# A change to a kernel

A Trainium2 kernel in raw Bass. Each change is traced through the code before it is run; then its result is given, and at the end why.

## The inputs

From the reference program:

~~~python
kernel_name = 'mk_conv_seq_d4_conv_nhwc96_r2_2deded'
~~~

The reference program's inputs, by name, type and shape:

~~~text
x: float32 [8, 64, 64, 48]
L0_conv_w_qkv: float32 [48, 144]
L0_conv_b_qkv: float32 [144]
L0_conv_w_ln: float32 [48, 48]
L0_conv_b_ln: float32 [48]
L0_conv_bn_gamma: float32 [48]
L0_conv_bn_beta: float32 [48]
L0_conv_bn_mean: float32 [48]
L0_conv_bn_var: float32 [48]
L0_conv_w1: float32 [1, 1, 96, 96]
L0_conv_b1: float32 [96]
L0_conv_w2: float32 [3, 3, 96, 96]
L0_conv_b2: float32 [96]
L0_conv_w3: float32 [1, 1, 96, 48]
L0_conv_b3: float32 [48]
L1_conv_dw_kernel: float32 [3, 3, 1, 48]
L1_conv_dw_bias: float32 [48]
L1_conv_pw_kernel: float32 [1, 1, 48, 48]
L1_conv_pw_bias: float32 [48]
L1_conv_gamma: float32 [48]
L1_conv_beta: float32 [48]
L1_conv_moving_mean: float32 [48]
L1_conv_moving_var: float32 [48]
L2_conv_Wr: float32 [48, 4]
L2_conv_br: float32 [4]
L2_conv_Wpw: float32 [4, 48, 192]
L2_conv_bpw: float32 [4, 192]
L2_conv_Wdw: float32 [4, 3, 3, 192]
L2_conv_bdw: float32 [4, 192]
L2_conv_Wpwl: float32 [4, 192, 48]
L2_conv_bpwl: float32 [4, 48]
L2_conv_g1: float32 [192]
L2_conv_b1: float32 [192]
L2_conv_m1: float32 [192]
L2_conv_v1: float32 [192]
L2_conv_g2: float32 [192]
L2_conv_b2: float32 [192]
L2_conv_m2: float32 [192]
L2_conv_v2: float32 [192]
L2_conv_g3: float32 [48]
L2_conv_b3: float32 [48]
L2_conv_m3: float32 [48]
L2_conv_v3: float32 [48]
L3_conv_dw_kernel: float32 [3, 3, 1, 48]
L3_conv_dw_bias: float32 [48]
L3_conv_pw_kernel: float32 [1, 1, 48, 48]
L3_conv_pw_bias: float32 [48]
L3_conv_gamma: float32 [48]
L3_conv_beta: float32 [48]
L3_conv_moving_mean: float32 [48]
L3_conv_moving_var: float32 [48]
~~~

## The kernel

This version passes the check below. Parts that the changes do not touch are left out, as marked.

~~~python
from contextlib import ExitStack
import concourse.bass as bass
from concourse import mybir
F32 = mybir.dt.float32
F32R = mybir.dt.float32r
ALU = mybir.AluOpType
ACT = mybir.ActivationFunctionType
AX = mybir.AxisListType
IMAGES, H, W, C = 8, 64, 64, 48
C2 = 2 * C
TOKENS = H * W
PAIRS = H // 2
HALF = TOKENS // 2
STEP = 2
RUN = PAIRS // STEP
EXPERTS = 4
# ... lines 17 to 19 left out
TAPS = 9
WP = W + 2
BANK = 512
# ... lines 23 to 29 stand in the diff
BN_EPS = 1e-3
SLOPE = 0.2
# ... lines 32 to 41 left out
Y_ALL = Y_B3 + 1
E_BOTTOM, E_OTHER, E_ALL = M1, M1 + M2, M1 + 3 * M2
SPARE = ODD_AT - C
APART = C2 - 2 * SPARE
# ... lines 46 to 52 stand in the diff
    def __init__(self, banks, readers, first_free=False):
        assert len(readers) % 2 == 0
        self.banks, self.readers, self.first_free = banks, readers, first_free
    def bank(self, k):
        return self.banks[k % 2]
    def take(self, pe, image, k):
        sem, each, nth = self.readers[k - 2]
        if k >= 2:
            pe.wait_ge(sem, image * each + nth)
        elif not self.first_free and (not isinstance(image, int) or image > 0):
            pe.wait_ge(sem, image * each)
        return self.banks[k % 2]
# ... lines 65 to 68 left out
        self.engine, self.image, self.k = engine, image, 0
# ... lines 70 to 75 left out
def columns(ap, offset, dims):
    return bass.AP(ap.tensor, ap.offset + offset, [list(ap.ap[0])] + [list(d) for d in dims])
# ... lines 78 to 80 left out
def conv_chain_kernel(nc, a, out):
    ctx = ExitStack()
    with ctx:
        def sb(name, shape, dt=F32):
            return ctx.enter_context(nc.sbuf_tensor(name, shape, dt))
# ... lines 86 to 89 left out
        col0 = sb("col0", [P2, Z_ROWS])
# ... lines 91 to 97 stand in the diff
        invm, shiftm = sb("invm", [128, 2, 2]), sb("shiftm", [128, 2, 2])
        inv0 = sb("inv0", [C + 1, 1])
# ... lines 100 to 106 stand in the diff
        b2s = sb("b2s", [C2, 1])
        wt_h, wt_l = ({n: sb(f"wt_{part}{n}", [128, 5, P2], F32R) for n in (L1, L3)} for part in "hl")
        conv_bias = sb("conv_bias", [P2, 2])
        wpw = sb("wpw", [C2, EXPERTS, M])
        wr, br = sb("wr", [P2, EXPERTS]), sb("br", [128, EXPERTS])
# ... lines 112 to 136 stand in the diff
        y1_h, y1_h_again = (y1_parts[0:C2, part, :, :] for part in range(2))
        y2 = [t[0:C2, 0:2, :].rearrange("p a n -> p (a n)") for t in (xq, y1)]
# ... lines 139 to 146 left out
        dwa = sb("dwa", [128, H, W])
        dwb = sb("dwb", [128, PAIRS, W])
# ... lines 149 to 154 stand in the diff
        def scratch(partitions, width):
            at = scratch_used[0]
# ... lines 157 to 160 left out
        wqkv, wln, w1a, w1b = scratch(C + 1, 3 * C), scratch(C, C), scratch(C, C2), scratch(C2 + 1, C2)
        bn_fold = scratch(C + 1, P2 + 1)
        wv_t, p1, p1b = scratch(C, C + 1), scratch(C, C2 + 1), scratch(C, C2 + 1)
# ... lines 164 to 171 left out
        banks = [ctx.enter_context(nc.psum_tensor(f"bank{n}", [128, BANK], F32)) for n in range(8)]
# ... lines 173 to 175 left out
        cleared, masks_ready = sem("cleared"), sem("masks_ready")
        prep_pe, prep_dve, prep_act = (sem(n) for n in ("prep_pe", "prep_dve", "prep_act"))
        x_loaded = sem("x_loaded")
        xt_done, qk_done, g_done, m2_done, xqt_done = (sem(n) for n in ("xt_done", "qk_done", "g_done", "m2_done", "xqt_done"))
        conv1_done, conv2_done, w3_done, l1_done = (sem(n) for n in ("conv1_done", "conv2_done", "w3_done", "l1_done"))
        rw_done, expand_done, project_done, l3_done, outt_done = (sem(n) for n in ("rw_done", "expand_done", "project_done", "l3_done", "outt_done"))
        xcm_ready, squared, q4_ready, root_q, root_k = (sem(n) for n in ("xcm_ready", "squared", "q4_ready", "root_q", "root_k"))
        norm_q, norm_k = sem("norm_q"), sem("norm_k")
        u_ready, q_scaled, k_scaled = sem("u_ready"), sem("q_scaled"), sem("k_scaled")
        gs_ready, gt_done = sem("gs_ready"), sem("gt_done")
        gt_ready, w1_ready = sem("gt_ready"), sem("w1_ready")
        xq_ready, y1_slope, y1_max, y1h_ready, y1l_ready, y1l_last = (
            sem(n) for n in ("xq_ready", "y1_slope", "y1_max", "y1h_ready", "y1l_ready", "y1l_last"))
# ... lines 189 to 192 left out
        tap1_ready, edge_cleared, y1l_edges = sem("tap1_ready"), sem("edge_cleared"), sem("y1l_edges")
        apart_copied, shifts_copied = ([sem(f"{n}_copied{p}") for p in range(PIECES)] for n in ("apart", "shifts"))
        diag_ready, taps_done = sem("diag_ready"), sem("taps_done")
        h1b_ready, h1a_ready, h2_ready = (sem(n) for n in ("h1b_ready", "h1a_ready", "h2_ready"))
        v3_ready, ah3_ready, al3_ready = (sem(n) for n in ("v3_ready", "ah3_ready", "al3_ready"))
        sync_waits = sem("sync_waits")
        outc_ready, ot_ready, stored = sem("outc_ready"), sem("ot_ready"), sem("stored")
        attn_chain, attn2_chain = Chain(sem("attn_chain"), 7), Chain(sem("attn2_chain"), 2)
        weight_chain = Chain(sem("weight_chain"), 11)
        rk_ready, mean_sum, pc_ready = sem("rk_ready"), sem("mean_sum"), sem("pc_ready")
        project_weight_chain = Chain(sem("project_weight_chain"), 4)
        tap_step, x2_read = sem("tap_step"), sem("x2_read")
        one_placed, xt_loaded = sem("one_placed"), sem("xt_loaded")
        A_XT, A_QK, A_G, A_M2, A_XQ = 0, 4, 8, 9, 10
# ... lines 207 to 213 stand in the diff
                      + [(rwz_ready, 1, 1), (h1b_ready, 6, 2)]
                      + [(h1b_ready, 6, n + 3) for n in range(4)] + [(h1a_ready, 8, n + 1) for n in range(8)])
# ... lines 216 to 228 stand in the diff
        OTHER_UNITS = PAIRS // UNIT_ROWS
# ... lines 230 to 261 left out
        LAST = IMAGES - 1
# ... lines 263 to 265 left out
        tok_flat = tok[:, :, :, :].rearrange("p i b c -> p (i b c)")
        tap_diag = tok_flat[:, 0:TAPS * 128]
        dyn_last = tok_flat[:, TAPS * 128:TAPS * 128 + Y_ALL]
# ... lines 269 to 274 stand in the diff
            return ot_apart if image is LAST - 1 else ot
# ... lines 276 to 309 left out
        for par in range(2):
# ... lines 311 to 325 left out
        for r0, rows, src in ((U_BPW, EXPERTS, a["L2_conv_bpw"]), (U_BDW, EXPERTS, a["L2_conv_bdw"]),
                              (U_WDW, EXPERTS * TAPS, a["L2_conv_Wdw"].rearrange("e h w m -> (e h w) m"))):
            load(tab192[r0:r0 + rows, :], src)
        cleared_tiles = [w1b, tab96, w3p, pw[L1], pw[L3], wr]
        def y1_tokens(k):
            return y1[:, k % Y1_BUFFERS, :].rearrange("p (j w) -> p j w", w=W)
# ... lines 332 to 339 stand in the diff
            if not isinstance(value, int) or value > 0:
                engine.wait_ge(semaphore, value)
# ... lines 342 to 348 stand in the diff
            for n, tile in enumerate(cleared_tiles):
                nc.vector.memset(tile[:], 0.0).then_inc(cleared, 1)
            steps = [0]
            def step(instruction, name=None):
                instruction.then_inc(prep_dve, 1)
                steps[0] += 1
                dve.wait_ge(prep_dve, steps[0])
                if name is not None:
                    marks[name] = steps[0]
            step(nc.vector.memset(inv0[:], 1.0))
# ... lines 359 to 367 stand in the diff
                step(nc.vector.tensor_tensor(inv, inv, gamma, ALU.mult))
                step(nc.vector.tensor_tensor(shift, inv, mean, ALU.mult))
                step(nc.vector.tensor_tensor(shift, beta, shift, ALU.subtract))
            dve.wait_ge(prep_pe, 1)
# ... lines 372 to 379 left out
            for at in (C, P2):
# ... lines 381 to 387 stand in the diff
            step(nc.vector.tensor_reduce(qk_mean[:, :], qk, axis=AX.X, op=ALU.add))
# ... lines 389 to 391 left out
            dve.wait_ge(prep_pe, 4)
            step(nc.vector.tensor_copy(p1[:, 0:C], banks[4][0:C, 0:C]))
            step(nc.vector.tensor_copy(p1[:, C:C + 1], banks[4][0:C, C:C + 1]))
            step(nc.vector.tensor_copy(p1b[:, C:C2], banks[4][0:C, 0:C]))
# ... lines 396 to 402 stand in the diff
                w2_src = w2_f.rearrange("p (t o) -> p t o", t=TAPS)
# ... lines 404 to 420 left out
                step(nc.vector.tensor_copy(colm[:, :, :], banks[6][:, 0:2 * 64].rearrange("p (c u) -> p c u", c=2)[:, :, 0:U_ROWS]), "columns")
# ... lines 422 to 471 left out
                step(nc.vector.memset(h1a[:, :, 0:WP:WP - 1], 0.0))
# ... lines 473 to 488 stand in the diff
            def norms_of_q(image):
                dve.wait_ge(q4_ready, image + 1)
# ... lines 491 to 496 left out
            def norms_end(image):
                attn2_chain.begin(dve, image)
# ... lines 499 to 506 stand in the diff
                dve.wait_ge(g_done, 2 * image + 2)
                for at in (0, ODD_AT):
# ... lines 509 to 528 stand in the diff
                    chosen = range(done, done + steps_at[place])[steps]
# ... lines 530 to 563 left out
            def h1b_rows(f, n):
                par, g = n % 2, n // 2
                r0 = 1 + 2 * ROWS * g + par
                dve.wait_ge(expand_done, 13 * f + n + 2)
                nc.vector.tensor_scalar(h1b[:, r0:r0 + 2 * ROWS - 1:2, 1:W + 1],
                                        ring_b.bank(B_E + n)[:, :].rearrange("p (j w) -> p j w", w=W),
                                        dyn_of(f)[:, Y_B1 + 1:Y_B1 + 2], 0.0, ALU.add, ALU.max).then_inc(h1b_ready, 1)
            def conv1_out(image, f):
                if image is not None:
                    after(dve, l3_done, PCHUNKS * (image - 1))
# ... lines 574 to 587 stand in the diff
                    dve.wait_ge(y1_max, CHUNKS * image + CHUNKS)
                    dve.wait_ge(y1h_ready, CHUNKS * image + CHUNKS)
                    nc.vector.tensor_tensor(y1_view(y1_l, CHUNKS - 1), y1_tokens(CHUNKS - 1),
                                            y1_view(y1_h, CHUNKS - 1).bitcast(F32), ALU.subtract).then_inc(y1l_last, 1)
# ... lines 592 to 633 left out
            def mean_out(f):
# ... lines 635 to 637 left out
                nc.vector.scalar_tensor_tensor(out=mean_b[:, :], in0=ones[0:P2, :], scalar=mean[:, 0:1], in1=ones[0:P2, :],
                                               op0=ALU.mult, op1=ALU.mult).then_inc(mean_ready, 1)
            def route(f):
                dve.wait_ge(rw_done, f + 1)
                nc.vector.scalar_tensor_tensor(out=rwz[:, :], in0=ring_b.bank(B_RW)[:, 0:EXPERTS], scalar=1.0 / TOKENS, in1=br[:, :],
                                               op0=ALU.mult, op1=ALU.add).then_inc(rwz_ready, 1)
            def mix(chain, dst, src):
                chain(nc.vector.tensor_scalar(dst, src[:, 0, :], rw[0:dst.shape[0], 0:1], None, ALU.mult))
                for e in range(1, EXPERTS):
                    chain(nc.vector.scalar_tensor_tensor(out=dst, in0=src[:, e, :], scalar=rw[0:dst.shape[0], e:e + 1],
                                                         in1=dst, op0=ALU.mult, op1=ALU.add))
# ... lines 649 to 654 stand in the diff
                mix(weight_chain, wk[:, :], wpw[:, :, :])
# ... lines 656 to 660 left out
# ... lines 661 to 670 stand in the diff
                        .then_inc(pc_ready, 1)
            def iteration(f, attn, back):
# ... lines 673 to 679 stand in the diff
# ... lines 680 to 714 left out
                else:
# ... lines 716 to 722 stand in the diff
                    sums_out(attn)
# ... lines 724 to 728 left out
                conv1_weights(attn)
# ... lines 730 to 736 stand in the diff
# ... lines 737 to 761 left out
                for n in range(1, 4):
# ... lines 763 to 769 stand in the diff
# ... lines 770 to 798 left out
        def x_rows(image):
# ... lines 800 to 810 stand in the diff
            below, above = slice(r0 + 2, r0 + rows + 2), slice(r0, r0 + rows)
            here, behind = slice(r0, r0 + rows), slice(r0 + 1, r0 + rows + 1)
            own, dst = a_parts[n][:, :, :, :].bitcast(F32), b_parts.bitcast(F32)
            for to, frm in ((own[C:ODD_AT, :, behind, :], own[0:SPARE, :, below, :]),
# ... lines 815 to 817 left out
                to, frm = (t.rearrange("p a h w -> p a (h w)") for t in (to, frm))
                sp.dma_start(to, frm).then_inc(b_copied[n][m], 16)
            for to, frm in ((dst[APART:APART + rest, :, here, :], own[2 * SPARE:C, :, below, :]),
                            (dst[APART + rest:128, :, here, :], own[ODD_AT:P2, :, above, :])):
                to, frm = (t.rearrange("p a h w -> p a (h w)") for t in (to, frm))
# ... lines 823 to 855 left out
        def store(sp, image, chunks=range(4), steps=range(STEP)):
# ... lines 857 to 865 left out
        def beside_l1(sp, f, quarters):
            for m in quarters:
                chunks = min(m + 2, PCHUNKS)
                wait(sp, ah1_ready, PCHUNKS * f + chunks)
                wait(sp, al1_ready, PCHUNKS * f + chunks)
                wait(sp, conv2_done, CHUNKS * f + m + 2)
                copy_beside(sp, L1, m)
        def beside_l3(sp, b, l1_images, quarters=range(PCHUNKS)):
# ... lines 874 to 880 left out
        def _(sp):
# ... lines 882 to 896 left out
            for n in (L1, L3):
                for src, tile in zip(wt_beside[n], (wt_h[n], wt_l[n])):
                    dst = tile[:, :, :].bitcast(F32)
                    rest = C - 2 * SPARE
                    for to, frm in ((dst[C:ODD_AT, 0:3, :], src[0:SPARE, :, :]), (dst[P2:128, 0:3, :], src[SPARE:2 * SPARE, :, :]),
# ... lines 902 to 904 left out
                        sp.dma_start(to, frm).then_inc(wt_placed, 16)
# ... lines 906 to 913 stand in the diff
# ... lines 914 to 932 left out
            sp.wait_ge(stored, 16 * STORES * (IMAGES + 1))
        @block.gpsimd
        def _(pool):
            nc.gpsimd.memset(ident[:, :], 0.0).then_inc(masks_ready, 1)
            nc.gpsimd.memset(gram_mask[:, :], 0.0).then_inc(masks_ready, 1)
# ... lines 938 to 945 stand in the diff
                    pool.wait_ge(y1h_ready, CHUNKS * image + k + 1)
                    pool.wait_ge(y1_max, CHUNKS * image + k + 1)
# ... lines 948 to 960 left out
        def _(pe):
            def transpose_x(image, chunks):
                for n in chunks:
                    if n == 0:
                        pe.wait_ge(xt_loaded, 16 * XT_LOADS * (image + 1))
                        after(pe, one_placed, image)
# ... lines 967 to 977 stand in the diff
            nc.tensor.matmul(banks[2][0:P2 + 1, 0:3 * C], bn_fold[:, :], wqkv[:, :], start=True, stop=True).then_inc(prep_pe, 1)
            nc.tensor.matmul(banks[3][0:C, 0:C + 1], wqkv[:, 2 * C:3 * C], bn_fold[:, ODD_AT:], start=True, stop=True).then_inc(prep_pe, 1)
# ... lines 980 to 982 left out
            nc.tensor.matmul(banks[4][0:C, 0:C + 1], wln[:, :], wv_t[:, :], start=True, stop=True).then_inc(prep_pe, 1)
# ... lines 984 to 994 stand in the diff
                    nc.tensor.matmul(banks[6][half * M2:(half + 1) * M2, 64:64 + U_ROWS], tab192[:, M1:M],
                                     ident[0:U_ROWS, 0:U_ROWS], start=True, stop=True).then_inc(prep_pe, 1)
            def prepare_biases():
                pe.wait_ge(prep_dve, marks["columns"])
                for n, (layer, t) in enumerate(((L1, T_DWB1), (L3, T_DWB3))):
                    nc.tensor.matmul(banks[7][0:P2, 64 + n:65 + n], pw[layer][0:C, :], col96[0:C, t:t + 1],
                                     start=True, stop=True).then_inc(prep_pe, 1)
            def attention_scores(image, rounds):
                for r in rounds:
# ... lines 1004 to 1011 left out
                    for m in range(4):
                        i = 4 * r + m
                        for par, rows in enumerate((slice(0, ODD_AT), slice(ODD_AT, P2 + 1))):
                            last = nc.tensor.matmul(score_bank(2 * r + par)[:, m * C2:(m + 1) * C2],
# ... lines 1016 to 1018 left out
            def attention_sums(image, runs):
                bank = ring_a.bank(A_G)
                if runs.start == 0:
                    ring_a.take(pe, image, A_G)
                    pe.wait_ge(k_scaled, image + 1)
                    pe.wait_ge(x_loaded, 16 * X_LOADS * (image + 1))
                for i in runs:
                    for par, at in enumerate((0, ODD_AT)):
                        last = nc.tensor.matmul(bank[at:at + C, 0:SUMS], token(par, i, K_AT, C), token(par, i, X_AT, SUMS),
                                                start=i == 0, stop=i == RUN - 1)
                        if i == RUN - 1:
# ... lines 1030 to 1065 stand in the diff
                    bank = ring_c.take(pe, image, C_2 + k)
                    piece = min((k + 1) // 2, PIECES - 1)
                    def pixels(kh, kw):
# ... lines 1069 to 1078 left out
                    for kh in range(3):
                        rows, cols = pixels(kh, 0)
                        last = nc.tensor.matmul(bank[0:C2, :], w2_row[:, kh, :], y1_l[:, rows, cols], start=False, stop=kh == 2)
# ... lines 1082 to 1127 left out
            def expand(image, n):
                bank = ring_b.take(pe, image, B_E + n)
                par, g = n % 2, (n if n < 4 else n - 4) // 2
                parts = (((E_OTHER, g), (E_BOTTOM, g + 2)) if n < 4 else ((0, g),))
                for part, (at, g) in enumerate(parts):
                    last = expand_rows(bank[:, :], at, par, slice(g * ROWS, (g + 1) * ROWS), part == 0, part == len(parts) - 1)
                last.then_inc(expand_done, 1)
# ... lines 1135 to 1266 left out
                iteration(f, f + 1, f - 1)
# ... lines 1268 to 1273 stand in the diff
            def x_out(image, chunks):
# ... lines 1275 to 1278 left out
            def scores_out(image, groups):
# ... lines 1280 to 1291 stand in the diff
            def root_of_k(image):
# ... lines 1293 to 1319 stand in the diff
                _, dst, c, _ = unit(n)
                if n == OTHER_UNITS:
# ... lines 1322 to 1327 stand in the diff
                taps, dst, c = last_unit(n)
                nc.scalar.activation(dst, taps[0], ACT.Identity, bias=dyn_last[:, Y_DWB + c:Y_DWB + c + 1],
                                     scale=dyn_last[:, Y_DW + c * TAPS:Y_DW + c * TAPS + 1]).then_inc(tap1_ready, 1)
# ... lines 1331 to 1410 left out
            def h1a_rows(f, n):
                par, g = n % 2, (n - 4) // 2
                r0 = 1 + 2 * ROWS * g + par
                act.wait_ge(expand_done, 13 * f + n + 2)
                nc.scalar.activation(h1a[:, r0:r0 + 2 * ROWS - 1:2, 1:W + 1],
                                     ring_b.bank(B_E + n)[:, :].rearrange("p (j w) -> p j w", w=W), ACT.Relu,
                                     bias=dyn_of(f)[:, Y_B1:Y_B1 + 1]).then_inc(h1a_ready, 1)
# ... lines 1418 to 1536 left out
~~~

## The check

Each version is built for the chip and then run in the instruction-level simulator with its race detector on. The run must end, and the outputs must be finite and agree with the reference within bounds. A version can fail by a data race, a semaphore race, a deadlock, NaN or inf, wrong values, a read of memory that it has not written, or a refusal by the build. The simulator fills memory that was never written with NaN and refuses most reads of bytes that still belong to an earlier tile.

## Change 1, to the kernel above

~~~diff
--- before.py
+++ after.py
@@ -23,7 +23,7 @@
 CHUNKS = TOKENS // BANK
 PCHUNKS = HALF // BANK
 ROWS = BANK // W
-Q_AT, X_AT, ONE_AT, K_AT, TOK = 0, C, 2 * C, 2 * C + 1, 3 * C + 1
+X_AT, ONE_AT, K_AT, TOK = 0, C, C + 1, 2 * C + 1
 ODD_AT = 64
 P2 = ODD_AT + C
 SUMS = 2 * C + 1
@@ -46,7 +46,7 @@
 B_COPIES, WT_COPIES, X2_COPIES = 6, 24, 8
 THIRD = C2 // 3
 W2_LOADS = 6
-X_LOADS, XT_LOADS, STORES = STEP, 2 * STEP, 2 * STEP
+X_LOADS, XT_LOADS, STORES = 2 * STEP, 2 * STEP, 2 * STEP
 Y1_BUFFERS = 3
 PIECES = 4
 class Ring:
@@ -91,7 +91,7 @@
         b2c = sb("b2c", [C2, 1])
         ident = sb("ident", [128, 128])
         ones = sb("ones", [128, 128])
-        gram_mask = sb("gram_mask", [SUMS, C])
+        gram_mask = sb("gram_mask", [SUMS, P2])
         pick = sb("pick", [C2, P2], F32R)
         mask_half = sb("mask_half", [128, 2])
         inv96, shift96 = sb("inv96", [P2, 4]), sb("shift96", [P2, 4])
@@ -100,7 +100,7 @@
         qk_mean = sb("qk_mean", [P2 + 1, 2])
         qkw = sb("qkw", [P2 + 1, C2])
         wva_aug = sb("wva_aug", [SUMS, C2])
-        w1_cur = sb("w1_cur", [C2 + 1, C2])
+        w1_q, w1_x = sb("w1_q", [P2, C2]), sb("w1_x", [P2 + 1, C2])
         w2_h, w2_l = sb("w2_h", [128, TAPS, C2], F32R), sb("w2_l", [128, TAPS, C2], F32R)
         w2_row = sb("w2_row", [C2, 3, C2], F32R)
         w3p = sb("w3p", [C2, ODD_AT])
@@ -112,25 +112,23 @@
         wpl = sb("wpl", [128, EXPERTS, 2, C])
         lin, lin_const = sb("lin", [128, Y_ALL, EXPERTS]), sb("lin_const", [128, Y_ALL])
         s1, s2, u, r = (sb(n, [128, k, 2 * RUN]) for n, k in (("s1", 2), ("s2", 1), ("u", 2), ("r", 1)))
-        twin = sb("twin", [P2, C])
-        gt, gm = sb("gt", [SUMS, C]), sb("gm", [SUMS, C])
-        rk = sb("rk", [C, 1])
+        twin = sb("twin", [P2, P2])
+        rk = sb("rk", [P2, 1])
+        gs = sb("gs", [P2, SUMS])
         msum, mean = sb("msum", [P2, PCHUNKS]), sb("mean", [P2, 1])
         rwz, rw = sb("rwz", [128, EXPERTS]), sb("rw", [128, EXPERTS])
         dyn = sb("dyn", [128, Y_ALL])
         routed = sb("routed", [P2, M])
         wk, mean_b = routed[0:C2, :], routed[:, 0:128]
-        gs = sb("gs", [P2, SUMS])
         ew_h, ew_l = (sb(n, [C2, E_ALL], F32R) for n in ("ew_h", "ew_l"))
-        mixed = sb("mixed", [128, 2 * C])
-        pk = mixed[:, :].rearrange("p (c f) -> p c f", c=2)
-        prod = mixed[:, 0:Y_ALL * EXPERTS].rearrange("p (y e) -> p y e", e=EXPERTS)
         pc = sb("pc", [128, 3, C])
         with nc.sbuf_tensor("y1_low", [128, (H + 2) * WP], F32R) as y1_low:
             y1_l = y1_low[0:C2, :].rearrange("p (h w) -> p h w", w=WP)
         tok = sb("tok", [128, RUN, 2, TOK])
+        q2 = sb("q2", [128, RUN, P2])
         xcm = sb("xcm", [P2 + 1, RUN * 128])
-        xq = sb("xq", [C2 + 1, 2, BANK])
+        xq = sb("xq", [P2, 2, BANK])
+        gt, gm = xq[0:SUMS, 0, 0:P2], xq[0:SUMS, 0, 128:128 + P2]
         y1_buffers = sb("y1", [P2, Y1_BUFFERS, BANK])
         y1, x2_m = y1_buffers[0:C2, :, :], y1_buffers[:, :, :]
         y1_parts = sb("y1_parts", [128, 2, H + 2, WP], F32R)
@@ -149,6 +147,7 @@
         dwa_flat, dwb_flat = dwa[:, :, :].rearrange("p h w -> p (h w)"), dwb[:, :, :].rearrange("p h w -> p (h w)")
         outc = dwa_flat[0:P2, HALF:2 * HALF]
         q4 = dwa_flat[:, 0:2 * RUN * C]
+        mixed = dwa_flat[:, 2 * RUN * C:2 * RUN * C + 2 * C]
         ot = dwb_flat[:, 0:2 * RUN * C]
         h1a_flat = h1a[:, :, :].rearrange("p h w -> p (h w)")
         scratch_used = [0]
@@ -207,7 +206,7 @@
         ring_a = Ring(banks[0:2], [(xcm_ready, 4, n + 1) for n in range(4)]
                       + [(squared, 16, 2 * n + 2) for n in (2, 3, 6, 7)]
                       + [(gt_ready, 2, 2), (w1_ready, 1, 1)]
-                      + [(xq_ready, CHUNKS, n + 1) for n in range(CHUNKS)])
+                      + [(xq_ready, PCHUNKS, n + 1) for n in range(PCHUNKS)])
         B_W3, B_L1, B_RW, B_HALO, B_E = 0, (4, 5, 6, 7), 8, 9, 10
         ring_b = Ring(banks[2:4], [(v_ready, PCHUNKS, n + 1) for n in range(PCHUNKS)]
                       + [(x2_ready, PCHUNKS, n + 1) for n in range(PCHUNKS)]
@@ -216,13 +215,15 @@
         def score_bank(n):
             r, par = n // 2, n % 2
             return banks[4 + par] if r % 2 == 0 else ring_a.bank(A_QK + r - 1 + par)
-        C_1, C_2 = 0, 8
-        ring_c = Ring(banks[4:6], [(y1_max, CHUNKS, n + 1) for n in range(CHUNKS)]
+        C_1, C_2 = 0, 2
+        ring_c = Ring(banks[4:6], [(y1_max, CHUNKS, n + 1) for n in (4, 5)]
                       + [(y2_ready, CHUNKS, n + 1) for n in range(CHUNKS)])
         D_P, D_L3, D_OUT = 0, {0: 4, 2: 6}, (5, 7, 8, 9)
         ring_d = Ring(banks[6:8], [(ah3_ready, PCHUNKS, n + 1) for n in range(PCHUNKS)]
                       + [(outc_ready, PCHUNKS, 1), (ot_ready, 4, 1), (outc_ready, PCHUNKS, 3),
                          (ot_ready, 4, 2), (ot_ready, 4, 3), (ot_ready, 4, 4)], first_free=True)
+        def conv1_bank(k):
+            return banks[4 + 2 * (k // 2 % 2) + k % 2]
         def l3_bank(m):
             return banks[4 + m // 2] if m % 2 else ring_d.bank(D_L3[m])
         UNIT_ROWS = 2 * ROWS
@@ -269,6 +270,8 @@
         ot_apart = tok_flat[:, RUN * TOK:RUN * TOK + 2 * RUN * C]
         def dyn_of(image):
             return dyn_last if image is LAST else dyn[:, :]
+        def mixed_of(image):
+            return tok_flat[:, 1280:1280 + 2 * C] if image is LAST else mixed
         def outc_of(image):
             return xcm[0:P2, :] if image is LAST - 1 else outc
         def ot_of(image):
@@ -332,8 +335,14 @@
         def y1_view(tile, k):
             r0 = 1 + 2 * ROWS * (k // 2) + k % 2
             return tile[:, r0:r0 + 2 * ROWS - 1:2, 1:W + 1]
-        def tokens(at, outer=()):
-            return columns(tok[:, :, :, :], at, [*outer, [TOK, 2 * RUN], [1, C]])
+        def tokens(at):
+            return columns(tok[:, :, :, :], at, [[2 * TOK, RUN], [TOK, 2], [1, C]])
+        def queries():
+            return columns(q2[:, :, :], 0, [[P2, RUN], [ODD_AT, 2], [1, C]])
+        def by_token(tile, at):
+            return tile[:, at, :].rearrange("p (i b) -> p i b", b=2)
+        def each_channel(tile, at):
+            return columns(tile[:, at, :], 0, [[2, RUN], [1, 2], [0, C]])
         def token(par, i, at, n):
             return tok[:, i, par, at:at + n]
         def after(engine, semaphore, value):
@@ -342,7 +351,7 @@
         marks = {}
         H1B_WRITES, H1A_WRITES = 6, 8
         POOL_CHUNKS = CHUNKS - 1
-        expand_beside = {7: (), 8: (9, 10, 11), **{k: (k + 2,) for k in range(7)}}
+        expand_beside = ((2,), (3, 4), (5, 6), (7, 8), (9, 10, 11))
         block = ctx.enter_context(nc.Block())
         @block.vector
         def _(dve):
@@ -359,9 +368,9 @@
             for tile in (p1, p1b, bn_fold, col0, gs, twin):
                 step(nc.vector.memset(tile[:], 0.0))
             step(nc.vector.memset(tok[:, :, :, ONE_AT], 1.0))
-            step(nc.vector.memset(tok[:, :, 1, X_AT - SPARE:X_AT], 1.0))
+            step(nc.vector.memset(q2[:, :, C:ODD_AT], 1.0))
+            step(nc.vector.memset(w1_x[:, :], 0.0))
             step(nc.vector.memset(xcm[C2:P2 + 1, :], 1.0))
-            step(nc.vector.memset(xq[C2:C2 + 1, :, :], 1.0))
             step(nc.vector.memset(ones[:], 1.0))
             def fold_norm(inv, shift, gamma, mean, beta):
                 step(nc.vector.reciprocal(inv, inv))
@@ -381,7 +390,8 @@
                 step(nc.vector.tensor_copy(bn_fold[:, at:at + 1], ident[0:C + 1, C:C + 1]))
                 step(nc.vector.tensor_copy(bn_fold[0:C, at:at + 1], shift96[0:C, L0:L0 + 1]), "bn_fold")
             for at in (0, ODD_AT):
-                step(nc.vector.tensor_copy(twin[at:at + C, :], ident[at:at + C, at:at + C]))
+                for to in (0, ODD_AT):
+                    step(nc.vector.tensor_copy(twin[at:at + C, to:to + C], ident[at:at + C, at:at + C]))
             dve.wait_ge(prep_pe, 3)
             step(nc.vector.tensor_copy(wv_t[:, :], banks[3][0:C, 0:C + 1]), "wv_t")
             qk = banks[2][0:P2 + 1, 0:C2].rearrange("p (s c) -> p s c", s=2)
@@ -396,7 +406,8 @@
             step(nc.vector.tensor_tensor(p1b[:, C2:C2 + 1], banks[4][0:C, C:C + 1], col0[0:C, Z_BLN:Z_BLN + 1], ALU.add), "p1")
             dve.wait_ge(prep_pe, 6)
             step(nc.vector.tensor_copy(wva_aug[:, :], banks[5][0:SUMS, 0:C2]))
-            step(nc.vector.tensor_copy(w1_cur[:, :], banks[6][0:C2 + 1, 0:C2]))
+            for at in (0, ODD_AT):
+                step(nc.vector.tensor_copy(w1_x[at:at + C + 1, :], banks[6][at:at + C + 1, 0:C2]))
             step(nc.vector.tensor_scalar(b2s[:, :], b2c[:, :], SLOPE, None, ALU.mult), "attention")
             def prepare_conv2():
                 dve.wait_ge(w2_loaded, 16 * W2_LOADS)
@@ -473,16 +484,16 @@
             def norms_begin(image):
                 attn_chain.begin(dve, image)
                 dve.wait_ge(squared, 16 * image + 16)
-                attn_chain(nc.vector.tensor_reduce(s1[:, 1, :], tokens(K_AT), axis=AX.X, op=ALU.add))
+                attn_chain(nc.vector.tensor_reduce(by_token(s1, 1), tokens(K_AT), axis=AX.X, op=ALU.add))
                 attn_chain(nc.vector.tensor_scalar_add(s1[:, 1, :], s1[:, 1, :], 1e-7))
             def factors_of_k():
                 nc.vector.reciprocal(u[:, 1, :], s1[:, 1, :]).then_inc(u_ready, 1)
             def scale_k(image):
                 dve.wait_ge(u_ready, 2 * image + 1)
                 k = tokens(K_AT)
-                nc.vector.tensor_tensor(k, k, columns(u[:, :, :], 2 * RUN, [[1, 2 * RUN], [0, C]]), ALU.mult).then_inc(k_scaled, 1)
+                nc.vector.tensor_tensor(k, k, each_channel(u, 1), ALU.mult).then_inc(k_scaled, 1)
             def squares_of_q():
-                attn_chain(nc.vector.tensor_reduce(s1[:, 0, :], tokens(Q_AT), axis=AX.X, op=ALU.add))
+                attn_chain(nc.vector.tensor_reduce(by_token(s1, 0), queries(), axis=AX.X, op=ALU.add))
             def factors_of_q():
                 attn_chain(nc.vector.tensor_scalar_add(s1[:, 0, :], s1[:, 0, :], 1e-7))
                 nc.vector.reciprocal(u[:, 0, :], s1[:, 0, :]).then_inc(u_ready, 1)
@@ -499,8 +510,8 @@
                 dve.wait_ge(root_q, image + 1)
                 attn2_chain(nc.vector.reciprocal(r[:, 0, :], s2[:, 0, :]))
                 attn2_chain(nc.vector.tensor_tensor(r[:, 0, :], r[:, 0, :], u[:, 0, :], ALU.mult))
-                q = tokens(Q_AT)
-                nc.vector.tensor_tensor(q, q, columns(r[:, :, :], 0, [[1, 2 * RUN], [0, C]]), ALU.mult).then_inc(q_scaled, 1)
+                q = queries()
+                nc.vector.tensor_tensor(q, q, each_channel(r, 0), ALU.mult).then_inc(q_scaled, 1)
                 attn2_chain.end()
             def sums_apart(image):
                 bank = ring_a.bank(A_G)
@@ -509,20 +520,20 @@
                     nc.vector.tensor_copy(gs[at:at + C, :], bank[at:at + C, 0:SUMS]).then_inc(gs_ready, 1)
             def sums_out(image):
                 bank = ring_a.bank(A_G)
-                both_parities = bank[0:SUMS, 128:128 + C]
+                both_parities = bank[0:SUMS, 128:128 + P2]
                 dve.wait_ge(gt_done, image + 1)
                 nc.vector.tensor_copy(gt[:, :], both_parities).then_inc(gt_ready, 1)
                 nc.vector.tensor_tensor(gm[:, :], both_parities, gram_mask[:, :], ALU.mult).then_inc(gt_ready, 1)
             def norm_of_k(image):
                 bank = ring_a.bank(A_M2)
                 dve.wait_ge(m2_done, image + 1)
-                nc.vector.tensor_scalar_max(rk[:, :], bank[0:C, C2:C2 + 1], 1e-12).then_inc(norm_k, 1)
+                nc.vector.tensor_scalar_max(rk[:, :], bank[0:P2, C2:C2 + 1], 1e-12).then_inc(norm_k, 1)
             def conv1_weights(image):
                 bank = ring_a.bank(A_M2)
                 dve.wait_ge(root_k, image + 1)
                 nc.vector.reciprocal(rk[:, :], rk[:, :]).then_inc(rk_ready, 1)
                 dve.wait_ge(rk_ready, image + 1)
-                nc.vector.tensor_scalar(w1_cur[0:C, :], bank[0:C, 0:C2], rk[:, 0:1], None, ALU.mult).then_inc(w1_ready, 1)
+                nc.vector.tensor_scalar(w1_q[:, :], bank[0:P2, 0:C2], rk[:, 0:1], None, ALU.mult).then_inc(w1_ready, 1)
             def depthwise_at(image, place, steps=slice(None)):
                 if image is not None:
                     done = sum(steps_at[:place])
@@ -574,14 +585,13 @@
                     after(dve, x2_copied, 16 * X2_COPIES * image)
                     nc.vector.memset(y1_parts[APART:C2, 0, 1:H + 1, 0:WP:WP - 1].bitcast(F32), 0.0).then_inc(edge_cleared, 1)
                 for k in range(CHUNKS + 1):
-                    for n in expand_beside[k] if f is not None else ():
-                        if n < 4:
-                            h1b_rows(f, n)
+                    for n in ({0: (2,), 1: (3,)}.get(k, ()) if f is not None else ()):
+                        h1b_rows(f, n)
                     if k < 1 or image is None:
                         continue
                     depthwise_at(f, BY_CONV1 + k - 1)
                     dve.wait_ge(y1_slope, CHUNKS * image + k)
-                    bank, buffer = ring_c.bank(C_1 + k - 1)[0:C2, :], (k - 1) % Y1_BUFFERS
+                    bank, buffer = conv1_bank(k - 1)[0:C2, :], (k - 1) % Y1_BUFFERS
                     nc.vector.tensor_tensor(y1_view(y1_h, k - 1), bank.rearrange("p (j w) -> p j w", w=W), y1_tokens(k - 1), ALU.max).then_inc(y1h_ready, 1)
                     nc.vector.tensor_tensor(y1[:, buffer, :], bank, y1[:, buffer, :], ALU.max).then_inc(y1_max, 1)
                 if image is not None:
@@ -649,6 +659,7 @@
             def mix_weights(f):
                 weight_chain.begin(dve, f)
                 dve.wait_ge(rw_ready, f + 1)
+                prod = mixed_of(f)[:, 0:Y_ALL * EXPERTS].rearrange("p (y e) -> p y e", e=EXPERTS)
                 weight_chain(nc.vector.tensor_tensor(prod[:, :, :], lin[:, :, :], columns(rw[:, :], 0, [[0, Y_ALL], [1, EXPERTS]]), ALU.mult))
                 weight_chain(nc.vector.tensor_reduce(dyn_of(f), prod[:, :, :], axis=AX.X, op=ALU.add))
                 weight_chain(nc.vector.tensor_tensor(dyn_of(f), dyn_of(f), lin_const[:, :], ALU.add))
@@ -661,10 +672,11 @@
                 weight_chain.end()
             def mix_project(f):
                 project_weight_chain.begin(dve, f)
-                mix(project_weight_chain, pk[:, :, :].rearrange("p c f -> p (c f)"),
+                mix(project_weight_chain, mixed_of(f),
                     wpl[:, :, :, :].rearrange("p e c f -> p e (c f)"))
                 project_weight_chain.end()
-            def project_weights():
+            def project_weights(f):
+                pk = mixed_of(f).rearrange("p (c f) -> p c f", c=2)
                 nc.vector.tensor_copy(pc[:, 0, :], pk[:, 0, :]).then_inc(pc_ready, 1)
                 for half in range(2):
                     nc.vector.tensor_scalar(pc[:, 1 + half, :], pk[:, 1, :], mask_half[:, half:half + 1], None, ALU.mult)\
@@ -673,7 +685,7 @@
                 conv2_out(f, back)
                 if attn is not None:
                     nc.vector.memset(tok[:, :, :, ONE_AT], 1.0)
-                    nc.vector.memset(tok[:, :, 1, X_AT - SPARE:X_AT], 1.0).then_inc(one_placed, 1)
+                    nc.vector.memset(q2[:, :, C:ODD_AT], 1.0).then_inc(one_placed, 1)
                 depthwise_at(back, BY_PROJECT)
                 w3_out(f, PCHUNKS - 1)
                 depthwise_at(back, BY_PROJECT + 1)
@@ -716,7 +728,7 @@
                     route(f)
                     mix_weights(f)
                     mix_project(f)
-                    project_weights()
+                    project_weights(f)
                     norms_of_q(attn)
                     sums_apart(attn)
                     norms_end(attn)
@@ -730,7 +742,7 @@
                 h1b_rows(f, 1)
                 if back is None:
                     mix_project(f)
-                    project_weights()
+                    project_weights(f)
                 conv1_out(attn, f)
             def last_iteration(f, back):
                 conv2_out(f, back)
@@ -763,7 +775,7 @@
                     h1b_rows(f, n)
                 mix_project(f)
                 dve.wait_ge(project_done, 2 * PCHUNKS * f)
-                project_weights()
+                project_weights(f)
                 dve.wait_ge(h1b_ready, H1B_WRITES * (f + 1))
                 third, fourth = LAST_STEPS.index((4, 5)), LAST_STEPS.index((4, 8))
                 depthwise_last(slice(0, third))
@@ -800,11 +812,17 @@
             return a["x"][image].rearrange("(i j b) w c -> b j w i c", j=STEP, b=2)
         def load_x(sp, image):
             src = x_rows(image)
+            for par in range(2):
+                for j in range(STEP):
+                    dst = columns(tok[j * W:(j + 1) * W, :, :, :], par * TOK + X_AT, [[2 * TOK, RUN], [1, C]])
+                    sp.dma_start(dst, src[par, j]).then_inc(x_loaded, 16)
+        def load_xt(sp, image):
+            src = x_rows(image)
             wait(sp, conv2_done, CHUNKS * image)
-            for at, of, landed in ((TOK + X_AT - ODD_AT, 0, xt_loaded), (TOK + X_AT, 1, xt_loaded), (X_AT, 0, x_loaded)):
+            for par in range(2):
                 for j in range(STEP):
-                    dst = columns(tok[j * W:(j + 1) * W, :, :, :], at, [[2 * TOK, RUN], [1, C]])
-                    sp.dma_start(dst, src[of, j]).then_inc(landed, 16)
+                    dst = q2[j * W:(j + 1) * W, :, par * ODD_AT:par * ODD_AT + C]
+                    sp.dma_start(dst, src[par, j]).then_inc(xt_loaded, 16)
         def copy_beside(sp, n, m):
             r0, rows = m * ROWS, ROWS
             rest = C - 2 * SPARE
@@ -906,8 +924,10 @@
             def iteration(f, attn, back):
                 beside_l1(sp, f, (0, 1))
                 if attn is not None:
+                    load_xt(sp, attn)
+                beside_l1(sp, f, (2, 3))
+                if attn is not None:
                     load_x(sp, attn)
-                beside_l1(sp, f, (2, 3))
                 if back is not None:
                     beside_l3(sp, back, f + 1, (0,))
                 copy_x2(sp, f, 0)
@@ -938,8 +958,10 @@
             pool.wait_ge(masks_ready, 2)
             nc.gpsimd.affine_select(out=ident[:, :], in_=ident[:, :], compare_op=ALU.not_equal, fill=1.0,
                                     base=0, pattern=[[-1, 128]], channel_multiplier=1).then_inc(masks_ready, 1)
-            nc.gpsimd.affine_select(out=gram_mask[:, :], in_=gram_mask[:, :], compare_op=ALU.not_equal, fill=1.0,
-                                    base=-(C + 1), pattern=[[-1, C]], channel_multiplier=1).then_inc(masks_ready, 1)
+            for at in (0, ODD_AT):
+                half = gram_mask[:, at:at + C]
+                nc.gpsimd.affine_select(out=half, in_=half, compare_op=ALU.not_equal, fill=1.0,
+                                        base=-(C + 1), pattern=[[-1, C]], channel_multiplier=1).then_inc(masks_ready, 1)
             def split_y1(image):
                 zeros = y1_l.bitcast(F32)
                 for k in range(POOL_CHUNKS):
@@ -967,11 +989,10 @@
                     bank = ring_a.take(pe, image, A_XT + n)
                     for m in range(4):
                         i = 4 * n + m
-                        both_rows = columns(tok[:, :, :, :], (2 * i + 1) * TOK + X_AT - ODD_AT, [[1, P2]])
-                        last = nc.tensor.transpose(bank[0:P2, m * 128:(m + 1) * 128], both_rows, ident[:, :])
+                        last = nc.tensor.transpose(bank[0:P2, m * 128:(m + 1) * 128], q2[:, i, :], ident[:, :])
                     last.then_inc(xt_done, 1)
             pe.wait_ge(norm_loaded, 16 * NORM_LOADS)
-            pe.wait_ge(masks_ready, 4)
+            pe.wait_ge(masks_ready, 5)
             nc.tensor.matmul(banks[0][ODD_AT:P2, 0:Z_ROWS], tab0[:, :], ident[0:Z_ROWS, 0:Z_ROWS], start=True, stop=True)
             nc.tensor.matmul(banks[0][0:C, 0:Z_ROWS], tab0[:, :], ident[0:Z_ROWS, 0:Z_ROWS], start=True, stop=True).then_inc(prep_pe, 1)
             pe.wait_ge(prep_dve, marks["bn_fold"])
@@ -984,11 +1005,15 @@
             transpose_x(0, (2, 3))
             pe.wait_ge(prep_dve, marks["p1"])
             nc.tensor.matmul(banks[5][0:SUMS, 0:C2], p1[:, :], w1a[:, :], start=True, stop=True).then_inc(prep_pe, 1)
-            nc.tensor.matmul(banks[6][0:C2 + 1, 0:C2], p1b[:, :], w1a[:, :], start=True, stop=False)
-            nc.tensor.matmul(banks[6][0:C2 + 1, 0:C2], ident[0:C2 + 1, 0:C2 + 1], w1b[:, :], start=False, stop=True).then_inc(prep_pe, 1)
+            for at in (0, ODD_AT):
+                rows = banks[6][at:at + C + 1, 0:C2]
+                nc.tensor.matmul(rows, p1b[:, C:C2 + 1], w1a[:, :], start=True, stop=False)
+                last = nc.tensor.matmul(rows, ident[0:C2 + 1, C:C2 + 1], w1b[:, :], start=False, stop=True)
+            last.then_inc(prep_pe, 1)
             pe.wait_ge(prep_dve, marks["attention"])
             def prepare_columns():
                 pe.wait_ge(loaded, 16 * len(loads))
+                pe.wait_ge(y1_max, CHUNKS)
                 nc.tensor.transpose(banks[7][0:P2, 0:T_ROWS], tab96[:, :], ident[0:T_ROWS, 0:T_ROWS]).then_inc(prep_pe, 1)
                 nc.tensor.transpose(banks[6][:, 0:U_ROWS], tab192[:, 0:M1], ident[0:U_ROWS, 0:U_ROWS]).then_inc(prep_pe, 1)
                 for half in range(2):
@@ -1030,36 +1055,50 @@
                             last.then_inc(g_done, 1)
             def attention_gather(image):
                 pe.wait_ge(gs_ready, 2 * image + 2)
-                nc.tensor.matmul(ring_a.bank(A_G)[0:SUMS, 128:128 + C], gs[:, :], twin[:, :], start=True, stop=True).then_inc(gt_done, 1)
+                nc.tensor.matmul(ring_a.bank(A_G)[0:SUMS, 128:128 + P2], gs[:, :], twin[:, :], start=True, stop=True).then_inc(gt_done, 1)
             def attention_weights(image, back):
                 bank = ring_a.take(pe, image, A_M2)
                 if back is not None:
                     pe.wait_ge(outc_ready, PCHUNKS * back + 1)
                 pe.wait_ge(gt_ready, 2 * image + 2)
-                nc.tensor.matmul(bank[0:C, 0:C2], gt[:, :], wva_aug[:, :], start=True, stop=True)
-                nc.tensor.matmul(bank[0:C, C2:C2 + 1], gm[:, :], ones[0:SUMS, 0:1], start=True, stop=True).then_inc(m2_done, 1)
+                nc.tensor.matmul(bank[0:P2, 0:C2], gt[:, :], wva_aug[:, :], start=True, stop=True)
+                nc.tensor.matmul(bank[0:P2, C2:C2 + 1], gm[:, :], ones[0:SUMS, 0:1], start=True, stop=True).then_inc(m2_done, 1)
             def conv1(image, f):
-                for k in range(CHUNKS + 1):
-                    if image is not None and k < CHUNKS:
-                        if k == 0:
+                for j in range(PCHUNKS + 1):
+                    units = expand_beside[j] if f is not None else ()
+                    if j < PCHUNKS:
+                        if j == 0:
                             pe.wait_ge(q_scaled, image + 1)
-                        par, i0 = k % 2, 4 * (k // 2)
-                        bank = ring_a.take(pe, image, A_XQ + k)
+                        bank = ring_a.take(pe, image, A_XQ + j)
                         for m in range(4):
-                            last = nc.tensor.transpose(bank[0:C2, m * 128:(m + 1) * 128],
-                                                       token(par, i0 + m, Q_AT, C2), ident[:, :])
+                            last = nc.tensor.transpose(bank[0:P2, m * 128:(m + 1) * 128], q2[:, 4 * j + m, :], ident[:, :])
                         last.then_inc(xqt_done, 1)
-                    if image is not None and k > 0:
-                        if k == 1:
-                            pe.wait_ge(w1_ready, image + 1)
-                        bank = ring_c.take(pe, image, C_1 + k - 1)
-                        if f is not None and k <= 2:
-                            after(pe, outc_ready, PCHUNKS * (f - 1) + 2 * k)
-                        pe.wait_ge(xq_ready, CHUNKS * image + k)
-                        nc.tensor.matmul(bank[0:C2, :], w1_cur[:, :], xq[:, (k - 1) % 2, :], start=True, stop=True)\
-                            .then_inc(conv1_done, 1)
-                    for n in expand_beside[k] if f is not None else ():
+                    for n in units[:1]:
                         expand(f, n)
+                    if j > 0:
+                        conv1_pair(image, f, j - 1)
+                    for n in units[1:]:
+                        expand(f, n)
+            def conv1_pair(image, f, j):
+                if j == 0:
+                    pe.wait_ge(w1_ready, image + 1)
+                    for par in range(2):
+                        ring_c.take(pe, image, C_1 + par)
+                    if f is not None:
+                        after(pe, outc_ready, PCHUNKS * f)
+                elif j == 1:
+                    if f is not None:
+                        after(pe, ot_ready, 4 * f)
+                else:
+                    pe.wait_ge(y1_max, CHUNKS * image + 2 * (j - 1))
+                pe.wait_ge(xq_ready, PCHUNKS * image + j + 1)
+                pixels = slice(j * BANK, (j + 1) * BANK)
+                for par, at in enumerate((0, ODD_AT)):
+                    nc.tensor.matmul(conv1_bank(2 * j + par)[0:C2, :], w1_q[at:at + C, :], xq[at:at + C, j % 2, :],
+                                     start=True, stop=False)
+                for par, at in enumerate((0, ODD_AT)):
+                    nc.tensor.matmul(conv1_bank(2 * j + par)[0:C2, :], w1_x[at:at + C + 1, :], xcm[at:at + C + 1, pixels],
+                                     start=False, stop=True).then_inc(conv1_done, 1)
             def conv2(image, first=False):
                 pe.wait_ge(edge_cleared, image + 1)
                 for k in range(CHUNKS):
@@ -1268,6 +1307,7 @@
             last_iteration(LAST, LAST - 1)
         @block.scalar
         def _(act):
+            load_xt(act, 0)
             load_x(act, 0)
             act.wait_ge(prep_dve, marks["variance"])
             nc.scalar.activation(inv96[0:C, L0:L0 + 1], inv96[0:C, L0:L0 + 1], ACT.Sqrt).then_inc(prep_act, 1)
@@ -1280,12 +1320,12 @@
                 for n in groups:
                     act.wait_ge(qk_done, 8 * image + n + 1)
                     src = score_bank(n)[:, 0:4 * C2].rearrange("p (m s c) -> p m s c", m=4, s=2)
-                    for s, at in enumerate((Q_AT, K_AT)):
-                        dst = columns(tok[:, :, :, :], (8 * (n // 2) + n % 2) * TOK + at, [[2 * TOK, 4], [1, C]])
+                    par, i0 = n % 2, 4 * (n // 2)
+                    for s, dst in enumerate((q2[:, i0:i0 + 4, par * ODD_AT:par * ODD_AT + C], tok[:, i0:i0 + 4, par, K_AT:K_AT + C])):
                         nc.scalar.activation(dst, src[:, :, s, :], ACT.Square).then_inc(squared, 1)
             def fourth_powers(image):
                 act.wait_ge(squared, 16 * image + 16)
-                nc.scalar.activation(q4.rearrange("p (n c) -> p n c", c=C), tokens(Q_AT), ACT.Square).then_inc(q4_ready, 1)
+                nc.scalar.activation(q4.rearrange("p (i b c) -> p i b c", b=2, c=C), queries(), ACT.Square).then_inc(q4_ready, 1)
             def root_of_q(image):
                 act.wait_ge(norm_q, image + 1)
                 nc.scalar.activation(s2[:, 0, :], s2[:, 0, :], ACT.Sqrt).then_inc(root_q, 1)
@@ -1293,27 +1333,29 @@
                 act.wait_ge(norm_k, image + 1)
                 nc.scalar.activation(rk[:, :], rk[:, :], ACT.Sqrt, scale=float(TOKENS)).then_inc(root_k, 1)
             def conv1_slope(image, f):
-                for k in range(CHUNKS + 1):
-                    if image is not None and k < CHUNKS:
-                        act.wait_ge(xqt_done, CHUNKS * image + k + 1)
-                        if k >= 2:
-                            act.wait_ge(conv1_done, CHUNKS * image + k - 1)
-                        nc.scalar.activation(xq[0:C2, k % 2, :], ring_a.bank(A_XQ + k)[0:C2, :], ACT.Copy).then_inc(xq_ready, 1)
-                    if k == CHUNKS and f is not None:
+                for j in range(PCHUNKS + 1):
+                    units = expand_beside[j] if f is not None else ()
+                    if j < PCHUNKS:
+                        act.wait_ge(xqt_done, PCHUNKS * image + j + 1)
+                        if j >= 2:
+                            act.wait_ge(conv1_done, CHUNKS * image + 2 * (j - 1))
+                        nc.scalar.activation(xq[:, j % 2, :], ring_a.bank(A_XQ + j)[0:P2, :], ACT.Copy).then_inc(xq_ready, 1)
+                    elif f is not None:
                         after(act, stored, 16 * STORES * f)
                         act.wait_ge(h1b_ready, H1B_WRITES * (f + 1))
                         first_tap(f, 0)
-                    if image is not None and k > 0:
+                    for n in units[:1]:
+                        if n >= 4:
+                            h1a_rows(f, n)
+                    for k in (2 * j - 1, 2 * j) if j > 0 else ():
                         act.wait_ge(conv1_done, CHUNKS * image + k)
-                        if k == CHUNKS and f is not None:
-                            h1a_rows(f, expand_beside[k][0])
                         if k > Y1_BUFFERS:
                             act.wait_ge(y1l_ready, POOL_CHUNKS * image + k - Y1_BUFFERS)
                         else:
                             after(act, y1l_last, image)
-                        nc.scalar.activation(y1[:, (k - 1) % Y1_BUFFERS, :], ring_c.bank(C_1 + k - 1)[0:C2, :], ACT.Copy, scale=SLOPE)\
+                        nc.scalar.activation(y1[:, (k - 1) % Y1_BUFFERS, :], conv1_bank(k - 1)[0:C2, :], ACT.Copy, scale=SLOPE)\
                             .then_inc(y1_slope, 1)
-                    for n in expand_beside[k][k == CHUNKS:] if f is not None else ():
+                    for n in units[1:]:
                         if n >= 4:
                             h1a_rows(f, n)
             def first_tap(image, n):
@@ -1322,6 +1364,8 @@
                     act.wait_ge(h1a_ready, H1A_WRITES * (image + 1))
                 if n == 1:
                     act.wait_ge(h1b_ready, H1B_WRITES * (image + 1))
+                if n == OTHER_UNITS + 1:
+                    act.wait_ge(pc_ready, 3 * image + 3)
                 nc.scalar.activation(dst, tap_input(n, 0), ACT.Identity, bias=dyn[:, Y_DWB + c:Y_DWB + c + 1],
                                      scale=dyn[:, Y_DW + c * TAPS:Y_DW + c * TAPS + 1]).then_inc(tap1_ready, 1)
             def last_first_tap(n):
~~~

### Trace

1. The hunks in order.
 - Token layout: `X_AT, ONE_AT, K_AT, TOK = 0, 48, 49, 97`; X_LOADS becomes 4.
 - `gram_mask` and `twin` widen to 112 columns. `w1_cur` splits into `w1_q` and `w1_x`, and `rk` gets 112 rows.
 - `q2` is new. `gt`/`gm` move into `xq` buffer 0, and `mixed` into `dwa_flat` (the last image uses `tok_flat`).
 - Ring A has four xq entries; ring C has two conv1 entries; `conv1_bank` spans banks 4 to 7.
 - `expand_beside` becomes five tuples; views `tokens`, `queries`, `by_token`, `each_channel`.
 - DVE prep, norms, gram and conv1 output; SP `load_x`/`load_xt`; one more pool mask; PE transposes, prep, `conv1_pair`; ACT squares, `conv1_slope`, and a `first_tap` wait.

2. Does anything alias the shrunken `tok`? `with nc.sbuf_tensor("y1_low"...)` closes before `tok` is allocated, so `y1_l` (66*66 = 4356 words) shares bytes with what follows. New `tok` is 16*2*97 = 3104 words and `q2` is 1792, so `xcm` starts near 4896. `y1_l` therefore covers `tok` and `q2` up to about `i` = 11, and misses `xcm`, which conv1 now reads.

3. Can a `y1_l` write hit an untransposed `q2` column? Pair j writes rows 1+16j..16+16j, words 66+1056j to 1122+1056j. Pairs 0 and 1 stay inside `tok`. Pair 2 (2178..3234) reaches `q2` chunk 0 (3104..3552); pair 3 (3234..4290) reaches chunks 0 to 2. PE issues transpose j before pair j-1, and the Trainium skill's TensorE page says matmuls complete in program order. Pair 2 is thus behind transposes 0..3, and the pool waits `y1h_ready` and `y1_max`. The edge clears are left out in part, but what prints puts waits at the head of the pool's loop. The main writes close.

4. The opposite direction: conv2 reads `y1_l` while new x lands? `load_xt` holds `wait(sp, conv2_done, CHUNKS * image)`; `load_x` lost that wait but follows `load_xt` on SP (and on ACT for image 0). With image 1 that is 8, all of conv2(0). Then DVE rewrites `q2[:, :, C:ODD_AT]` and `ONE_AT` after `conv2_out`, and PE waits `one_placed`. Each load set is four DMAs, 64 per image, matching both constants.

5. Squares over unread x? `scores_out` writes `q2[:, i0:i0+4, ...]` after scores of round n//2, which use `xcm` chunk r, made from transpose r of the same four `i`. X in `tok` stays raw until the sums, which wait `x_loaded`. Columns 48..63 remain 1, so `xcm` row 48 is 1; row 112 is 1 from `xcm[C2:P2+1]`.

6. Gram values. Columns are X, one, K as before. The mask sets p = 49+j in each half; columns 48..63 are zero. `twin` has zeros there too, so `gt` and `gm` rows are defined; `rk` becomes max(0, 1e-12), giving a finite reciprocal. Output columns 128..239 fit one bank. Masks: two memsets, ident, two halves, so 5, matching the PE wait.

7. `w1_x`: `p1b[:, C:C2+1]` gives 49 outputs, joined by `ident[0:97, 48:97]` picking `w1b` rows 48..96. These are the old `w1_cur` rows from C on. Groups at 0 and 64 occupy separate quadrants, so their `start` flags do not clear each other. DVE waits `prep_pe` 6, and the count is unchanged.

8. `gt`/`gm` in `xq`: ACT overwrites buffer 0 after `xqt_done`, behind the m2 matmuls in PE order. Next image's `sums_out` follows `conv1_out`, which waited all `y1_slope`, hence all `conv1_done`. `y2` also lies in `xq`, but `w3_out` precedes `sums_out` on DVE.

9. conv1 banks. k = 0..7 map to 4,5,6,7,4,5,6,7. Pair 2 waits `y1_max` 2, pair 3 waits 4. conv2 takes 4 and 5 after `y1_max` 5 and 6, the right last users. Pair 0 waits y2 8*image and outc 4f; pair 1 waits ot 4f. Ring D is `first_free`, so does project race with conv1 chunks 6 and 7? conv2's last chunk needs `y1l_last`, issued after `y1_max` 8, if project follows conv2; that PE order is left out. Each bank gets one row tile (0 or 64), so the PSUM collision across row tiles does not arise.

10. Deadlock in the new interleaving? PE: T0, e2, T1, e3, pair 0, e4, T2, e5, pair 1, e6, T3, e7, pair 2, e8, e9, pair 3, e10, e11. T1 takes ring slot 11, waiting `w1_ready`, which DVE gave earlier. e4 and e5 wait h1b 5 and 6, from DVE at k = 0, 1 before any slope wait. e6 waits h1a 1: ACT did row 4 after slopes 1 and 2. e7 waits row 5, which ACT does before slope 3. e10 waits row 8, done at the end of j = 3; e11 waits row 9, done ahead of slopes 7 and 8. Slope 4 waits `y1l_ready` 1, slope 8 waits 5, raised by the pool, which DVE feeds. It drains.

11. `prepare_columns` waits `y1_max` 8. If its call preceded conv1(0) it would hang; the call is left out, and the wait matches banks 6 and 7 being conv1's.

12. `mixed` at dwa words 1536..1631: above `q4` (ends 1536), below `outc` (2048). Depthwise unit 3 covers 1024..2047 and now waits `pc_ready` 3f+3, the last `pk` read. Project(back) reads those words too; `mix_weights(f)` follows `rw_ready`, and `project_weights` already rewrites `pc` there with no later wait of its own, so project is behind. For the last image 1280..1375 clears `dyn_last` at 1152 and `ot_apart` at 1552..3088 of 3104.

13. Operands: three free dimensions in `each_channel` and `queries` fit the 3-D patterns of the Trainium skill's DVE page. Space grows by roughly 1.1 KiB; the total cannot be formed.

14. No fault followed. Riskiest is the `y1_l` write over `q2`, closed by transpose j preceding pair j-1 and by the pool's `y1_max` wait. The remaining doubt is left-out call order around banks 6 and 7. The forecast is a pass.

Verdict before the run: it passes the check (chance of passing: 77 in 100).

### Result

The version passed the check. It also gave the right result on a Trainium2 chip.

## Why change 1 passed

A near version failed with a data race:

~~~text
RaceCondition: Single-core race (core 0)
WRITE(dwa) without proper synchronization with prior op READ(dwa) which is DVE instruction #1184, but this WRITE is only synchronized with DVE instructions through #1179.
Prior Instruction I-1247 : DVE TensorCopy wait:S[project_done]>=56 out=[dt.float32@pc_set:[[144, 128], [1, 48]]] in=[dt.float32@dwa_set+1536:[[4096, 128], [1, 48]]]  update:S[pc_ready]++1
[cut]
~~~

From that version to this one (the hunks that bear on the fault; 4 others are left out):

~~~diff
--- before.py
+++ after.py
@@ -273,4 +271,6 @@
         def dyn_of(image):
             return dyn_last if image is LAST else dyn[:, :]
+        def mixed_of(image):
+            return tok_flat[:, 1280:1280 + 2 * C] if image is LAST else mixed
         def outc_of(image):
             return xcm[0:P2, :] if image is LAST - 1 else outc
@@ -672,8 +673,9 @@
             def mix_project(f):
                 project_weight_chain.begin(dve, f)
-                mix(project_weight_chain, pk[:, :, :].rearrange("p c f -> p (c f)"),
+                mix(project_weight_chain, mixed_of(f),
                     wpl[:, :, :, :].rearrange("p e c f -> p e (c f)"))
                 project_weight_chain.end()
-            def project_weights():
+            def project_weights(f):
+                pk = mixed_of(f).rearrange("p (c f) -> p c f", c=2)
                 nc.vector.tensor_copy(pc[:, 0, :], pk[:, 0, :]).then_inc(pc_ready, 1)
                 for half in range(2):
@@ -774,5 +776,5 @@
                 mix_project(f)
                 dve.wait_ge(project_done, 2 * PCHUNKS * f)
-                project_weights()
+                project_weights(f)
                 dve.wait_ge(h1b_ready, H1B_WRITES * (f + 1))
                 third, fourth = LAST_STEPS.index((4, 5)), LAST_STEPS.index((4, 8))
@@ -1363,4 +1365,6 @@
                 if n == 1:
                     act.wait_ge(h1b_ready, H1B_WRITES * (image + 1))
+                if n == OTHER_UNITS + 1:
+                    act.wait_ge(pc_ready, 3 * image + 3)
                 nc.scalar.activation(dst, tap_input(n, 0), ACT.Identity, bias=dyn[:, Y_DWB + c:Y_DWB + c + 1],
                                      scale=dyn[:, Y_DW + c * TAPS:Y_DW + c * TAPS + 1]).then_inc(tap1_ready, 1)
~~~

The easiest place to break was `mixed`, now a window of dwa words 1536 to 1631, since depthwise taps write dwa too. `project_weights` must read the mixed weights before any tap covers them.

In the near version every image used that window. Its message names a read by a DVE TensorCopy of `dwa_set+1536` into `pc`, under `project_done` >= 56. By `2 * PCHUNKS * f`, 56 means f = 7, the last image. The write to dwa was ordered with DVE only through #1179, and the read is #1184. The part of the message shown does not name the writer. It is likely a first tap on the scalar engine, since `last_first_tap` prints no wait on `pc_ready`.

This version moves the last image away: `tok_flat[:, 1280:1280 + 2 * C] if image is LAST else mixed`. Words 1280 to 1375 lie past `dyn_last`, which starts at 1152, and before `ot_apart`, which starts at 16*97 = 1552. No attention uses `tok` then.

Earlier images keep dwa and get `act.wait_ge(pc_ready, 3 * image + 3)`, all three reads, before unit 3.

The rule comes from the code and the message: a shared buffer's reader must be ordered before its next writer.

The trace in hindsight. The forecast was right. Step 12 decided it: it placed `mixed` at 1536..1631, tied `pc_ready` 3f+3 to the last `pk` read and checked 1280..1375 for room. It did not say why the last image had to move: `last_first_tap` has no such wait. Step 14 named the `y1_l` write over `q2` as riskiest instead.



The growth recounts to 1152 bytes, near the stated 1.1 KiB. Steps 3, 8, 9, 11 and 12 rest partly on left-out lines: edge clears, PE call order, when `prepare_columns` runs, and what precedes `rw_ready`. The simulator pass settles those doubts for the simulator; the chip run shows a right result.

To carry over. When a change moves a small operand into a buffer that later work overwrites, find the next writer after its last read for each variant of the loop, the last image included, and check that a wait or a separate place covers each.
